# Reordering of the per-step software pipeline: query projection, query normalisation and transpose, and output-weight transposes inside each attention step

A Trainium2 kernel in raw Bass, reviewed for correctness before it was run.

## The reference

~~~python
import numpy as np
import jax
import jax.numpy as jnp
def _softmax(x, axis=-1):
    return jax.nn.softmax(x, axis=axis)
def _gelu(x):
    return jax.nn.gelu(x, approximate=True)
def _silu(x):
    return jax.nn.silu(x)
def _sigmoid(x):
    return jax.nn.sigmoid(x)
def _layernorm(x, axis=-1, eps=1e-05):
    m = jnp.mean(x, axis=axis, keepdims=True)
    v = jnp.var(x, axis=axis, keepdims=True)
    return (x - m) / jnp.sqrt(v + eps)
def _scatter_add(tgt, idx, src, axis=0):
    return tgt.at[idx].add(src)
def _segment_sum(src, seg, n):
    return jax.ops.segment_sum(src, seg, n)
kernel_name = 'mk_seq_preln_d1_jaxref_r8_961147'
def setup_inputs(seed: int=0):
    np.random.seed(seed)
    _w = jnp.asarray
    def _L0_attn_setup():
        import jax, jax.numpy as jnp
        import numpy as np
        import math
        B, S, DM = (1, 256, 512)
        H, HKV, HD = (32, 8, 128)
        EPS = 1e-06
        NEG_INF = -1e+30
        def _alibi_slopes(n_heads: int) -> np.ndarray:
            start = 2 ** (-2 ** (-(math.log2(n_heads) - 3)))
            return np.array([start * start ** i for i in range(n_heads)], dtype=np.float32)
        def _rmsnorm(t, w):
            tf = t.astype(jnp.float32)
            inv = jax.lax.rsqrt(jnp.mean(tf * tf, axis=-1, keepdims=True) + EPS)
            return (tf * inv * w).astype(t.dtype)
        key = jax.random.key(seed)
        ks = jax.random.split(key, 5)
        std = 0.02
        return {'x': jax.random.normal(ks[0], (B, S, DM), dtype=jnp.float32), 'Wq': jax.random.normal(ks[1], (H * HD, DM), dtype=jnp.float32) * std, 'Wk': jax.random.normal(ks[2], (HKV * HD, DM), dtype=jnp.float32) * std, 'Wv': jax.random.normal(ks[3], (HKV * HD, DM), dtype=jnp.float32) * std, 'Wo': jax.random.normal(ks[4], (H * HD, DM), dtype=jnp.float32).T * (std / math.sqrt(2 * 32)), 'q_norm_w': jnp.ones((HD,), dtype=jnp.float32), 'k_norm_w': jnp.ones((HD,), dtype=jnp.float32)}
    _L0_attn_in = _L0_attn_setup()
    def _L0_ffn_setup():
        import jax, jax.numpy as jnp
        import numpy as np
        ALPHA = 32
        R = 16
        SCALING = ALPHA / R
        key = jax.random.key(seed)
        k1, k2, k3, k4 = jax.random.split(key, 4)
        B_, S, D = (4, 256, 512)
        H, r, O = (8, R, 512)
        x = jax.random.normal(k1, (B_, S, D), dtype=jnp.float32)
        A = jax.random.normal(k2, (H, r, D), dtype=jnp.float32) * 0.02
        Bm = jax.random.normal(k3, (H, O, r), dtype=jnp.float32) * 0.02
        Wr = jax.random.normal(k4, (H, D), dtype=jnp.float32) * 0.02
        br = jnp.zeros((H,), dtype=jnp.float32)
        return {'x': x, 'A': A, 'B': Bm, 'Wr': Wr, 'br': br}
    _L0_ffn_in = _L0_ffn_setup()
    _d = {'L0_attn_x': _L0_attn_in['x'], 'L0_attn_Wq': _L0_attn_in['Wq'], 'L0_attn_Wk': _L0_attn_in['Wk'], 'L0_attn_Wv': _L0_attn_in['Wv'], 'L0_attn_Wo': _L0_attn_in['Wo'], 'L0_attn_q_norm_w': _L0_attn_in['q_norm_w'], 'L0_attn_k_norm_w': _L0_attn_in['k_norm_w'], 'L0_ffn_A': _L0_ffn_in['A'], 'L0_ffn_B': _L0_ffn_in['B'], 'L0_ffn_Wr': _L0_ffn_in['Wr'], 'L0_ffn_br': _L0_ffn_in['br']}
    _x0 = _d['L0_attn_x']
    _d['L0_attn_x'] = jax.random.normal(jax.random.fold_in(jax.random.key(seed), 1), (2, 1024, 512), dtype=_x0.dtype)
    del _x0
    return _d
def reference(L0_attn_x, L0_attn_Wq, L0_attn_Wk, L0_attn_Wv, L0_attn_Wo, L0_attn_q_norm_w, L0_attn_k_norm_w, L0_ffn_A, L0_ffn_B, L0_ffn_Wr, L0_ffn_br):
    def _L0_attn_ref(x, Wq, Wk, Wv, Wo, q_norm_w, k_norm_w):
        import jax, jax.numpy as jnp
        import numpy as np
        import math
        B, S, DM = (1, 256, 512)
        H, HKV, HD = (32, 8, 128)
        EPS = 1e-06
        NEG_INF = -1e+30
        def _alibi_slopes(n_heads: int) -> np.ndarray:
            start = 2 ** (-2 ** (-(math.log2(n_heads) - 3)))
            return np.array([start * start ** i for i in range(n_heads)], dtype=np.float32)
        def _rmsnorm(t, w):
            tf = t.astype(jnp.float32)
            inv = jax.lax.rsqrt(jnp.mean(tf * tf, axis=-1, keepdims=True) + EPS)
            return (tf * inv * w).astype(t.dtype)
        b, s, _ = x.shape
        G = H // HKV
        q = (x @ Wq.T).reshape(b, s, H, HD).transpose(0, 2, 1, 3)
        k = (x @ Wk.T).reshape(b, s, HKV, HD).transpose(0, 2, 1, 3)
        v = (x @ Wv.T).reshape(b, s, HKV, HD).transpose(0, 2, 1, 3)
        q = _rmsnorm(q, q_norm_w)
        k = _rmsnorm(k, k_norm_w)
        qg = q.reshape(b, HKV, G, s, HD)
        scores = jnp.einsum('bkgqd,bksd->bkgqs', qg, k) / math.sqrt(HD)
        slopes = jnp.asarray(_alibi_slopes(H)).reshape(HKV, G)
        pos = jnp.arange(s, dtype=jnp.float32)
        rel = pos[None, :] - pos[:, None]
        bias = jnp.where(rel > 0, NEG_INF, slopes[:, :, None, None] * rel)
        attn = jax.nn.softmax(scores + bias[None], axis=-1)
        out = jnp.einsum('bkgqs,bksd->bkgqd', attn, v)
        out = out.reshape(b, H, s, HD).transpose(0, 2, 1, 3).reshape(b, s, H * HD)
        return out @ Wo.T
    def _L0_ffn_ref(x, A, B, Wr, br):
        import jax, jax.numpy as jnp
        import numpy as np
        ALPHA = 32
        R = 16
        SCALING = ALPHA / R
        H = A.shape[0]
        router_logits = jnp.einsum('bsd,hd->bsh', x, Wr) + br
        scores = H * jax.nn.softmax(router_logits, axis=-1)
        low = jnp.einsum('bsd,hrd->bshr', x, A)
        out = jnp.einsum('bshr,hor,bsh->bso', low, B, scores)
        return SCALING * out
    x = L0_attn_x
    x = x + _L0_attn_ref(_layernorm(x, axis=-1), L0_attn_Wq, L0_attn_Wk, L0_attn_Wv, L0_attn_Wo, L0_attn_q_norm_w, L0_attn_k_norm_w)
    x = x + _L0_ffn_ref(_layernorm(x, axis=-1), L0_ffn_A, L0_ffn_B, L0_ffn_Wr, L0_ffn_br)
    return x
_drawn_inputs = setup_inputs
def setup_inputs(seed=0):
    import zlib
    import numpy as np
    out = dict(_drawn_inputs(seed))
    spreads = {'L0_attn_q_norm_w': (1.0, 0.6), 'L0_attn_k_norm_w': (1.0, 0.6), 'L0_ffn_br': (0.0, 0.1)}
    factors = {'L0_attn_Wq': 3.269, 'L0_attn_Wk': 3.268}
    for name, (base, spread) in spreads.items():
        noise = np.random.default_rng([zlib.crc32(name.encode()), seed]).standard_normal(out[name].shape)
        drawn = base * np.exp(spread * noise) if base else spread * noise
        out[name] = jnp.asarray(drawn.astype(out[name].dtype))
    for name, factor in factors.items():
        out[name] = (out[name] * factor).astype(out[name].dtype)
    return out
~~~

## The kernel before

This version passed the check below.

Parts that the change does not touch are left out, as marked.

~~~python
import itertools
import math
from contextlib import ExitStack
import numpy as np
import concourse.bass as bass
from concourse import mybir
ALU = mybir.AluOpType
ACT = mybir.ActivationFunctionType
F32 = mybir.dt.float32
F32R = mybir.dt.float32r
P = 128
LN_EPS = 1e-5
RMS_EPS = 1e-6
NEG_INF = -1e30
LORA_SCALING = 32 / 16
BIG = 3e38
def alibi_slopes(n_heads):
    start = 2 ** (-2 ** (-(math.log2(n_heads) - 3)))
    return np.array([start * start ** i for i in range(n_heads)], dtype=np.float32)
def attention_lora_block(nc, x, Wq, Wk, Wv, Wo, q_norm_w, k_norm_w, A, B, Wr, br, out):
    NB, S, DM = x.shape
    HD = q_norm_w.shape[0]
    H = Wq.shape[0] // HD
    NG = Wk.shape[0] // HD
    G = H // NG
    NE, RK, _ = A.shape
    NT = S // P
    C = DM // P
    W512 = G * HD
    assert HD == P and W512 == 512 and DM == 512 and NE * RK == P and S == 1024
    slopes = alibi_slopes(H)
    CARRIERS = 16
    RING = 3
    LAG = RING - 1
    def q_parts(s):
        return [("q_part", s, c) for c in range(C)] + [("square_q", s)]
    def step(s, following):
        more_q = range(1, NT + 2 if following else NT)
        n = s
        turn = [("turn", "p", s - 1, j) for j in range(n)]
        value = [("values", s - 1, j) for j in range(n)]
        middle = [[turn[j + LAG], value[j]] for j in range(n - LAG)]
        last = value[max(0, n - LAG):]
        m = len(middle)
        cuts = [0, (m + 2) // 3, (2 * m + 2) // 3, m]
        part = [sum(middle[cuts[i]:cuts[i + 1]], []) for i in range(3)]
        weights = [[], [], [], []]
        if s == 0:
            weights = [[("turn", "wo", 0), ("turn", "wo", 1)], [("turn", "wo", 2)], [("turn", "wo", 3)], []]
        if following and NT - 4 <= s < NT - 2:
            weights[1] = [("turn", "wkv", s - (NT - 4))]
        if following and s == NT - 2:
            weights = [[("turn", "wq", 0)], [("turn", "wq", 1)], [("turn", "wq", 2), ("turn", "wq", 3)], []]
        plan = [("scores", s, 0)]
        plan += [("y", s - 2)] if s >= 2 else []
        plan += weights[0] + [("exp", s, 0)] + turn[:1]
        plan += [("scores", s, 1)] + turn[1:LAG] + part[0][:2] + [("exp", s, 1)] + weights[1] + part[0][2:]
        plan += [("scores", s, 2), ("invert", s, 0)] + part[1][:2] + weights[2] + [("exp", s, 2)]
        plan += [("normalise", s, 0), ("normalise", s, 1)] + part[1][2:]
        plan += [("norm_q", s + 1)] if s + 1 in more_q else []
        plan += [("scores", s, 3)] + part[2][:2] + weights[3] + [("exp", s, 3)] + part[2][2:]
        plan += [("turn", "q", s + 1)] if s + 1 in more_q else []
        q = q_parts(s + 2) if s + 2 in more_q and s + 2 < NT + 2 - (s == NT - 1) else []
        plan += q[:1] + last[:-1] + q[1:2] + [("invert", s, 1), ("normalise", s, 2), ("normalise", s, 3)] + last[-1:]
        return plan + q[2:] + ([("inv_q", s + 2)] if q else [])
    def tail(following):
        n, s = NT, NT - 1
        turn = [("turn", "p", s, j) for j in range(n)]
        value = [("values", s, j) for j in range(n)]
        pair = [[turn[j + LAG], value[j]] for j in range(n - LAG)]
        if not following:
            return [("y", NT - 2)] + turn[:LAG] + sum(pair, []) + value[n - LAG:] + [("y", NT - 1)]
        plan = [("kv", 0), ("y", NT - 2)] + turn[:LAG] + [("kv", 1)] + pair[0] + pair[1] + [("kv", 2)]
        plan += pair[2] + [("kv", 3), ("inv_k",)] + pair[3] + [("table", 0)] + pair[4] + pair[5]
        plan += value[n - 2:] + [("norm_k",)] + q_parts(NT + 1)[:2] + [("split_v",)] + q_parts(NT + 1)[2:]
        return plan + [("inv_q", NT + 1), ("turn", "k", 0), ("turn", "k", 1), ("table", 1), ("y", NT - 1), ("table", 2), ("table", 3)]
    PREPARE = ([("turn", "wkv", i) for i in range(C // 2)] + [("turn", "wq", c) for c in range(C)]
               + [("table", 0)] + [("kv", i) for i in range(NT // 2)] + [("inv_k",)] + q_parts(NT) + [("inv_q", NT)]
               + [("norm_k",), ("turn", "k", 0), ("turn", "k", 1), ("split_v",), ("norm_q", NT), ("turn", "q", NT)]
               + q_parts(NT + 1) + [("inv_q", NT + 1)] + [("table", h) for h in range(1, G)])
    GROUP = sum((step(s, True) for s in range(NT)), []) + tail(True)
    LAST_GROUP = sum((step(s, False) for s in range(NT)), []) + tail(False)
    UNIT_X, UNIT_LOW, n = {}, {}, 0
    for i in range(NT + 3):
        if i < NT:
            UNIT_X[i], n = n, n + 1
        if 0 <= i - 3 < NT:
            UNIT_LOW[i - 3], n = n, n + 1
    def signals(kind):
        return tuple(sum(x[0] == kind for x in plan) for plan in (PREPARE, GROUP, LAST_GROUP))
    q_counts = tuple(sum(x[0] == "q_part" and x[2] == C - 1 for x in plan) for plan in (PREPARE, GROUP, LAST_GROUP))
    COUNTS = {
        "turned": (3, NT, *signals("turn"), 2 * NT),
        "hi_done": (0, NT, *signals("turn"), 0),
        "lo_done": (3, NT, *signals("turn"), 2 * NT),
        "ln_stats": (0, NT, 0, 0, 0, NT), "ln_moments": (0, NT, 0, 0, 0, NT), "ln_var_eps": (0, 2, 0, 0, 0, 2),
        "ln_rstd": (0, 2, 0, 0, 0, 2), "xn_ready": (0, NT, 0, 0, 0, NT),
        "bias_ready": (0, 0, *signals("table"), 0),
        "kv_full": (0, 0, *signals("kv"), 0), "kv_squares": (0, 0, *signals("kv"), 0),
        "kv_copied": (0, 0, *signals("kv"), 0),
        "k_sum_eps": (0, 0, *signals("inv_k"), 0), "k_inv": (0, 0, *signals("inv_k"), 0),
        "k_normed": (0, 0, *signals("norm_k"), 0),
        "v_hi_done": (0, 0, *signals("split_v"), 0), "v_lo_done": (0, 0, *signals("split_v"), 0),
        "q_full": (0, 0, *q_counts, 0), "q_squares": (0, 0, *q_counts, 0), "q_sum_eps": (0, 0, *q_counts, 0),
        "q_inv": (0, 0, *q_counts, 0), "q_normed": (0, 0, *signals("norm_q"), 0),
        "s_full": (0, 0, *signals("scores"), 0), "s_max": (0, 0, *signals("scores"), 0),
        "p_exp": (0, 0, *signals("exp"), 0), "p_inv": (0, 0, *signals("invert"), 0),
        "p_ready": (0, 0, *signals("normalise"), 0),
        "o_full": (0, 0, *signals("y"), 0), "o_hi": (0, 0, *signals("y"), 0), "o_lo": (0, 0, *signals("y"), 0),
        "y_full": (0, 0, *signals("y"), 0), "y_added": (0, 0, *signals("y"), 0),
        "f_full": (0, 0, 0, 0, 0, NT), "f_max": (0, 0, 0, 0, 0, NT), "f_exp": (0, 0, 0, 0, 0, NT),
        "f_inv": (0, 0, 0, 0, 0, NT), "f_gate": (0, 0, 0, 0, 0, NT), "f_low": (0, 0, 0, 0, 0, NT),
        "f_out": (0, 0, 0, 0, 0, NT), "f_added": (0, 0, 0, 0, 0, NT),
    }
    def batch_at(name, b):
        pro, ln, prep, grp, last, ffn = COUNTS[name]
        return b * (ln + prep + (NG - 1) * grp + last + ffn) + pro
    def ln_at(name, b):
        return batch_at(name, b)
    def prepare_at(name, b):
        return batch_at(name, b) + COUNTS[name][1]
    def group_at(name, b, g):
        pro, ln, prep, grp, last, ffn = COUNTS[name]
        return batch_at(name, b) + g * grp + (ln + prep)
    def ffn_at(name, b):
        pro, ln, prep, grp, last, ffn = COUNTS[name]
        return batch_at(name, b) + (ln + prep + (NG - 1) * grp + last)
    def units(plan):
        return {x[1:]: n for n, x in enumerate(x for x in plan if x[0] == "turn")}
    def piece(s, j):
        return s * (s + 1) // 2 + j
    def follow(work, plan):
        for kind, *what in plan:
            if kind in work:
                work[kind](*what)
    with ExitStack() as ctx:
        def sb(name, shape, dt=F32):
            return ctx.enter_context(nc.sbuf_tensor(name, shape, dt))
        def psum(name, shape):
            return ctx.enter_context(nc.psum_tensor(name, shape, F32))
        def sem(name):
            return ctx.enter_context(nc.semaphore(name))
        xnT_hi = sb("xnT_hi", [P, C, S], F32R)
        xnT_lo = sb("xnT_lo", [P, C, S], F32R)
        y = sb("y", [P, NT, DM])
        wqT_hi = sb("wqT_hi", [P, C, W512], F32R)
        wqT_lo = sb("wqT_lo", [P, C, W512], F32R)
        wkvT_hi = sb("wkvT_hi", [P, C, 2 * HD], F32R)
        wkvT_lo = sb("wkvT_lo", [P, C, 2 * HD], F32R)
        woT_hi = sb("woT_hi", [P, G, DM], F32R)
        woT_lo = sb("woT_lo", [P, G, DM], F32R)
        wq_raw = sb("wq_raw", [P, G, DM])
        wkv_raw = sb("wkv_raw", [P, 2, DM])
        wo_raw = sb("wo_raw", [P, C, W512])
        kT_hi = sb("kT_hi", [P, S], F32R)
        kT_lo = sb("kT_lo", [P, S], F32R)
        v_hi = sb("v_hi", [P, NT, HD], F32R)
        v_lo = sb("v_lo", [P, NT, HD], F32R)
        rel = sb("rel", [P, S])
        bias = sb("bias", [P, G, S])
        probs = sb("probs", [P, 2, G, S])
        qn = sb("qn", [P, G, HD])
        qT_hi = sb("qT_hi", [P, 2, G, P], F32R)
        qT_lo = sb("qT_lo", [P, 2, G, P], F32R)
        pT_hi = sb("pT_hi", [P, RING, G * P], F32R)
        pT_lo = sb("pT_lo", [P, RING, G * P], F32R)
        oT_hi = sb("oT_hi", [P, G, P], F32R)
        oT_lo = sb("oT_lo", [P, G, P], F32R)
        arT = sb("arT", [P, C, P + NE])
        bT = sb("bT", [P, DM])
        ident = sb("ident", [P, P])
        slope_row = sb("slope_row", [P, H])
        minus_half = sb("minus_half", [P, NT])
        ln_eps = sb("ln_eps", [P, NT // 2])
        rms_eps = sb("rms_eps", [P, NT])
        scratch = sb("scratch", [P, CARRIERS, 1])
        wq_norm = sb("wq_norm", [P, 1])
        wk_norm = sb("wk_norm", [P, 1])
        wk_scaled = sb("wk_scaled", [P, 1])
        br_row = sb("br_row", [P, NE])
        stats = sb("stats", [P, NT, 6])
        moments = sb("moments", [P, NT, 2])
        var_eps = sb("var_eps", [P, NT])
        rstd = sb("rstd", [P, NT])
        k_sum = sb("k_sum", [P, NT])
        k_sum_eps_t = sb("k_sum_eps_t", [P, NT])
        k_inv_t = sb("k_inv_t", [P, NT])
        q_sum = sb("q_sum", [P, G])
        q_sum_eps_t = sb("q_sum_eps_t", [P, G])
        q_inv_t = sb("q_inv_t", [P, G])
        neg_max = sb("neg_max", [P, 2, G])
        p_sum = sb("p_sum", [P, 2, G])
        p_inv_t = sb("p_inv_t", [P, 2, G])
        f_neg_max = sb("f_neg_max", [P, NT])
        f_sum = sb("f_sum", [P, NT])
        f_inv_t = sb("f_inv_t", [P, NT])
        slots = probs[:].rearrange("p a h s -> p (a h) s")
        kv_raw = probs[:, 0, 0:2, :].rearrange("p a (t d) -> p (a t) d", d=2 * HD)
        k_norm = probs[:, 0, 2, :].rearrange("p (t d) -> p t d", d=HD)
        x_normed = slots[:, :, 0:DM]
        x_turned = slots[:, :, DM:2 * DM]
        low_gated = bias[:, 0, :].rearrange("p (t n) -> p t n", n=P)
        low_turned = bias[:, 1, :].rearrange("p (t n) -> p t n", n=P)
        a_raw = slots[:, 0, 0:DM]
        wr_raw = slots[0:NE, 1, 0:DM]
        b_raw = slots[:, 2, 0:DM].rearrange("p (o h r) -> p o h r", o=C, r=RK)
        f_logits, f_weights, f_gates = (
            bias[:, 2, i * NT * NE:(i + 1) * NT * NE].rearrange("p (t n) -> p t n", n=NE) for i in range(3))
        s_ps = psum("s_ps", [P, 1024])
        turn_ps = [psum(f"turn_ps{i}", [P, 512]) for i in range(RING)]
        q_ps = psum("q_ps", [P, 512])
        o_ps = psum("o_ps", [P, 512])
        y_ps = psum("y_ps", [P, 512])
        sems = {name: sem(name) for name in COUNTS}
        ident_ready = sem("ident_ready")
        rel_ready = sem("rel_ready")
        tables_ready = sem("tables_ready")
        wk_scaled_ready = sem("wk_scaled_ready")
        pool_step = sem("pool_step")
        small_loaded = sem("small_loaded")
        ffn_loaded = sem("ffn_loaded")
        x_loaded = [sem(f"x_loaded{i}") for i in range(NT // 2)]
        wkv_loaded = sem("wkv_loaded")
        wq_loaded = sem("wq_loaded")
        wo_loaded = sem("wo_loaded")
        stored = sem("stored")
        block = ctx.enter_context(nc.Block())
        def run_plans(engine, run, b, with_group=False):
            def prepared(name):
                return prepare_at(name, b) + (COUNTS[name][2] - COUNTS[name][3])
            run(PREPARE, prepared, lambda name: prepare_at(name, b), *([0] if with_group else []))
            with engine.Fori(0, NG - 1) as g:
                run(GROUP, lambda name: group_at(name, b, g), lambda name: group_at(name, b, g),
                    *([g + 1] if with_group else []))
            run(LAST_GROUP, lambda name: group_at(name, b, NG - 1), lambda name: group_at(name, b, NG - 1),
                *([NG - 1] if with_group else []))
        @block.sync
        def _(sp):
            x_v = x.rearrange("b (t p) d -> b p t d", p=P)
            out_v = out.rearrange("b (t p) d -> b p t d", p=P)
            wq_v = Wq.rearrange("(g h p) d -> g p h d", h=G, p=P)
            wk_v = Wk.rearrange("(g p) d -> g p d", p=P)
            wv_v = Wv.rearrange("(g p) d -> g p d", p=P)
            wo_v = Wo.rearrange("(c p) (g n) -> g p c n", p=P, n=W512)
            def load_wqkv(g):
                sp.dma_start(wkv_raw[:, 0, :], wk_v[g]).then_inc(wkv_loaded, 16)
                sp.dma_start(wkv_raw[:, 1, :], wv_v[g]).then_inc(wkv_loaded, 16)
                sp.dma_start(wq_raw[:], wq_v[g]).then_inc(wq_loaded, 16)
            def load_wo(g):
                sp.dma_start(wo_raw[:], wo_v[g]).then_inc(wo_loaded, 16)
            wo_turned = units(GROUP)["wo", G - 1] + 1
            def load_next(b, g, following):
                sp.wait_ge(sems["turned"], group_at("turned", b, g))
                load_wqkv(following)
                sp.wait_ge(sems["turned"], group_at("turned", b, g) + wo_turned)
                load_wo(following)
            def load_x(b):
                for i in range(NT // 2):
                    sp.dma_start(y[:, 2 * i:2 * i + 2, :], x_v[b, :, 2 * i:2 * i + 2, :]).then_inc(x_loaded[i], 16)
            def store(b):
                for t in range(NT):
                    sp.wait_ge(sems["f_added"], ffn_at("f_added", b) + t + 1)
                    sp.dma_start(out_v[b, :, t, :], y[:, t, :]).then_inc(stored, 16)
            load_x(0)
            load_wqkv(0)
# ... lines 266 to 276 left out
        def _(act):
# ... lines 278 to 286 left out
            def high(base, unit, target, source, scale=None):
                act.wait_ge(sems["turned"], base + unit + 1)
                if scale is None:
                    nc.scalar.activation(target, source, ACT.Copy).then_inc(sems["hi_done"], 1)
                else:
                    nc.scalar.activation(target, source, ACT.Copy, scale=scale).then_inc(sems["hi_done"], 1)
            with act.Fori(0, NB) as b:
# ... lines 294 to 297 left out
                def run(plan, at, start):
                    unit_of = units(plan)
                    base = start("turned")
                    def turn(what, *which):
# ... lines 302 to 312 left out
                        elif what == "wq":
                            high(base, unit, wqT_hi[:, which[0], :], bank)
                        elif what == "wo":
                            high(base, unit, woT_hi[:, which[0], :], bank)
                    def exp(s, h):
                        n = s * G + h
                        L = (s + 1) * P
# ... lines 320 to 323 left out
                    def square_q(s):
                        act.wait_ge(sems["q_full"], at("q_full") + s - 1)
                        for h in range(G):
                            last = nc.scalar.activation(qn[:, h, :], q_ps[:, h * HD:(h + 1) * HD], ACT.Square,
                                                        accum_out=q_sum[:, h:h + 1])
                        last.then_inc(sems["q_squares"], 1)
                    def kv(i):
                        act.wait_ge(sems["kv_full"], start("kv_full") + i + 1)
                        for t in range(2):
                            last = nc.scalar.activation(k_norm[:, 2 * i + t, :], s_ps[:, 512 * (i % 2) + t * 2 * HD:][:, 0:HD],
                                                        ACT.Square, accum_out=k_sum[:, 2 * i + t:2 * i + t + 1])
                        last.then_inc(sems["kv_squares"], 1)
                    def split_v():
                        act.wait_ge(sems["kv_copied"], start("kv_copied") + NT // 2)
# ... lines 338 to 340 left out
                    def values(s, j):
                        if j == s:
                            act.wait_ge(sems["o_full"], at("o_full") + s + 1)
                            nc.scalar.activation(oT_hi[:].rearrange("p h n -> p (h n)"), o_ps[:],
                                                 ACT.Copy).then_inc(sems["o_hi"], 1)
                    follow({"turn": turn, "exp": exp, "square_q": square_q, "kv": kv, "split_v": split_v,
                            "values": values}, plan)
                run_plans(act, run, b)
# ... lines 349 to 353 left out
        def _(pool):
# ... lines 355 to 375 left out
            with pool.Fori(0, NB) as b:
                layer_norm(lambda name: ln_at(name, b))
                def run(plan, at, start, g):
                    def inv_q(s):
                        n = at("q_sum_eps") + s - 2
                        pool.wait_ge(sems["q_squares"], at("q_squares") + s - 1)
# ... lines 382 to 386 left out
                    def normalise(s, h):
                        L = (s + 1) * P
# ... lines 389 to 393 left out
                    def table(h):
# ... lines 395 to 398 left out
                        nc.gpsimd.tensor_tensor(bias[:, h, :], rel[:],
                                                slope_row[:, bass.ds(g * G + h, 1)].to_broadcast((P, S)),
                                                ALU.mult).then_inc(sems["bias_ready"], 1)
                    follow({"inv_q": inv_q, "inv_k": inv_k, "normalise": normalise, "table": table}, plan)
                run_plans(pool, run, b, True)
                layer_norm(lambda name: ffn_at(name, b))
        @block.vector
        def _(dve):
# ... lines 407 to 409 left out
            for h in range(H):
                last = nc.vector.memset(slope_row[:, h:h + 1], float(slopes[h]))
            last.then_inc(tables_ready, 1)
            dve.wait_ge(small_loaded, 48)
            carriers = itertools.count()
# ... lines 415 to 439 left out
            def low(base, unit, target, source, high, scale=None):
                dve.wait_ge(sems["hi_done"], base + unit + 1)
                if scale is None:
                    nc.vector.tensor_tensor(target, source, high.bitcast(F32), ALU.subtract).then_inc(sems["lo_done"], 1)
                else:
                    nc.vector.scalar_tensor_tensor(target, source, scale, high.bitcast(F32), ALU.mult,
                                                   ALU.subtract).then_inc(sems["lo_done"], 1)
            with dve.Fori(0, NB) as b:
# ... lines 448 to 456 left out
                def run(plan, at, start):
                    unit_of = units(plan)
                    base = start("hi_done")
                    def turn(what, *which):
# ... lines 461 to 476 left out
                        elif what == "wq":
                            low(base, unit, wqT_lo[:, which[0], :], bank, wqT_hi[:, which[0], :])
                        elif what == "wo":
                            low(base, unit, woT_lo[:, which[0], :], bank, woT_hi[:, which[0], :])
                    def scores(s, h):
                        n = s * G + h
                        L = (s + 1) * P
# ... lines 484 to 486 left out
                        alone()
                        at_col = 512 * (h % 2) if L <= 512 else 0
                        nc.vector.tensor_tensor_reduce(
                            out=probs[:, s % 2, h, 0:L], in0=s_ps[:, at_col:at_col + L], in1=bias[:, h, S - L:S],
                            scale=-1.0, scalar=BIG, op0=ALU.add, op1=ALU.min,
                            accum_out=neg_max[:, s % 2, h:h + 1]).then_inc(sems["s_max"], 1)
                    def invert(s, i):
                        n = s * G + 2 * i + 1
                        dve.wait_ge(sems["p_exp"], at("p_exp") + n + 1)
                        nc.vector.reciprocal(p_inv_t[:, s % 2, 2 * i:2 * i + 2],
                                             p_sum[:, s % 2, 2 * i:2 * i + 2]).then_inc(sems["p_inv"], 1)
                    def norm_q(s):
                        dve.wait_ge(sems["q_inv"], at("q_inv") + s - 1)
                        nc.vector.tensor_tensor(qn[:], q_ps[:].rearrange("p (h d) -> p h d", h=G),
# ... lines 501 to 523 left out
                    def add_y(s):
                        dve.wait_ge(sems["y_full"], at("y_full") + s + 1)
                        nc.vector.tensor_tensor(y[:, s, :], y_ps[:], y[:, s, :], ALU.add).then_inc(sems["y_added"], 1)
                    follow({"turn": turn, "scores": scores, "invert": invert, "norm_q": norm_q, "kv": kv, "norm_k": norm_k,
                            "split_v": split_v, "values": values, "y": add_y}, plan)
                run_plans(dve, run, b)
                def fat(name):
                    return ffn_at(name, b)
                def y_ready(t):
                    if t == 0:
# ... lines 534 to 567 left out
        def _(pe):
            def turn(base, unit, sources, start_free=None):
# ... lines 570 to 572 left out
                for i, source in enumerate(sources):
                    last = nc.tensor.transpose(turn_ps[unit % RING][0:source.shape[1], i * width:(i + 1) * width],
                                               source, ident[0:width, 0:width])
                last.then_inc(sems["turned"], 1)
            def split_product(target, pairs, start=True, stop=True):
                for i, ((a_hi, a_lo), (b_hi, b_lo)) in enumerate(pairs):
                    for k, (a, m) in enumerate(((a_hi, b_hi), (a_hi, b_lo), (a_lo, b_hi))):
                        last = nc.tensor.matmul(target, a, m, start=start and i == 0 and k == 0,
                                                stop=stop and i == len(pairs) - 1 and k == 2)
                return last
            pe.wait_ge(ident_ready, 1)
            pe.wait_ge(ffn_loaded, 16 * (2 + C))
# ... lines 585 to 587 left out
            with pe.Fori(0, NB) as b:
# ... lines 589 to 592 left out
                def run(plan, at, start, g):
# ... lines 594 to 596 left out
                    def turn_what(what, *which):
# ... lines 598 to 615 left out
                        elif what == "wq":
                            if which[0] == 0:
                                pe.wait_ge(wq_loaded, 16 * ready)
                            sources = [wq_raw[:, h, which[0] * P:(which[0] + 1) * P] for h in range(G)]
                        elif what == "wo":
                            if which[0] == 0:
                                pe.wait_ge(wo_loaded, 16 * (ready if plan is LAST_GROUP else ready - 1))
                            sources = [wo_raw[:, c, which[0] * P:(which[0] + 1) * P] for c in range(C)]
                        turn(base, unit, sources)
                    def q_part(s, c):
                        if c == 0:
                            if plan is PREPARE and s == NT:
                                pe.wait_ge(sems["lo_done"], base + unit_of["wq", C - 1] + 1)
                            elif plan is GROUP and s == NT:
                                pe.wait_ge(sems["lo_done"], base + unit_of["wq", C - 1] + 1)
                            if not (plan is PREPARE and s == NT):
                                pe.wait_ge(sems["q_normed"], at("q_normed") + s - 1)
                        tok = slice(s % NT * P, (s % NT + 1) * P)
                        last = split_product(q_ps[:], [((xnT_hi[:, c, tok], xnT_lo[:, c, tok]), (wqT_hi[:, c, :], wqT_lo[:, c, :]))],
                                             start=c == 0, stop=c == C - 1)
                        if c == C - 1:
                            last.then_inc(sems["q_full"], 1)
                    def scores(s, h):
                        L = (s + 1) * P
                        n = s * G + h
                        if h == 0 and s == 0:
                            pe.wait_ge(sems["lo_done"], base)
                        elif h == 0:
# ... lines 644 to 648 left out
                        for c in range(0, L, 512):
                            w = min(512, L - c)
                            at_col = 512 * (h % 2) if L <= 512 else c
                            last = split_product(s_ps[:, at_col:at_col + w],
                                                 [((qT_hi[:, s % 2, h, :], qT_lo[:, s % 2, h, :]),
                                                   (kT_hi[:, c:c + w], kT_lo[:, c:c + w]))])
                        last.then_inc(sems["s_full"], 1)
                    def kv(i):
                        if i == 0 and plan is PREPARE:
                            pe.wait_ge(sems["lo_done"], base + unit_of["wkv", C // 2 - 1] + 1)
                        elif i == 0:
# ... lines 660 to 662 left out
                        for t in range(2):
                            tok = slice((2 * i + t) * P, (2 * i + t + 1) * P)
                            col = 512 * (i % 2) + t * 2 * HD
                            last = split_product(s_ps[:, col:col + 2 * HD],
                                                 [((xnT_hi[:, c, tok], xnT_lo[:, c, tok]), (wkvT_hi[:, c, :], wkvT_lo[:, c, :]))
                                                  for c in range(C)])
                        last.then_inc(sems["kv_full"], 1)
                    def values(s, j):
                        if s == 0:
                            pe.wait_ge(sems["v_lo_done"], at("v_lo_done"))
                        r = piece(s, j) % RING
                        pe.wait_ge(sems["lo_done"], base + unit_of["p", s, j] + 1)
                        last = split_product(o_ps[:], [((v_hi[:, j, :], v_lo[:, j, :]), (pT_hi[:, r, :], pT_lo[:, r, :]))],
                                             start=j == 0, stop=j == s)
                        if j == s:
                            last.then_inc(sems["o_full"], 1)
                    def y_product(s):
                        pe.wait_ge(sems["o_lo"], at("o_lo") + s + 1)
                        if s == 0:
                            pe.wait_ge(sems["lo_done"], base + unit_of["wo", G - 1] + 1)
                        else:
                            pe.wait_ge(sems["y_added"], at("y_added") + s)
                        split_product(y_ps[:], [((oT_hi[:, h, :], oT_lo[:, h, :]), (woT_hi[:, h, :], woT_lo[:, h, :]))
                                                for h in range(G)]).then_inc(sems["y_full"], 1)
                    follow({"turn": turn_what, "q_part": q_part, "scores": scores, "kv": kv, "values": values,
                            "y": y_product}, plan)
                run_plans(pe, run, b, True)
                def fat(name):
                    return ffn_at(name, b)
                for i in range(NT + 4):
                    if i < NT:
                        pe.wait_ge(sems["xn_ready"], fat("xn_ready") + i + 1)
                        turn(fat("lo_done"), UNIT_X[i], [x_normed[:, i, c * P:(c + 1) * P] for c in range(C)])
                    if 0 <= i - 1 < NT:
# ... lines 697 to 700 left out
                        for c in range(C):
                            last = nc.tensor.matmul((q_ps, o_ps)[t % 2][:, 0:P + NE], x_turned[:, t, c * P:(c + 1) * P],
                                                    arT[:, c, :], start=c == 0, stop=c == C - 1)
                        last.then_inc(sems["f_full"], 1)
                    if 0 <= i - 3 < NT:
                        t = i - 3
# ... lines 707 to 714 left out
_INS = ["L0_attn_x", "L0_attn_Wq", "L0_attn_Wk", "L0_attn_Wv", "L0_attn_Wo", "L0_attn_q_norm_w", "L0_attn_k_norm_w",
        "L0_ffn_A", "L0_ffn_B", "L0_ffn_Wr", "L0_ffn_br"]
def kernel(**inputs):
# ... lines 718 to 721 left out
    for name in _INS:
        a = np.ascontiguousarray(inputs[name])
        arrays[f"in_{name}"] = a
        args.append(nc.dram_tensor(f"in_{name}", a.shape, mybir.dt.from_np(a.dtype), kind="ExternalInput").ap())
    shape = inputs["L0_attn_x"].shape
    args.append(nc.dram_tensor("out_0", shape, F32, kind="ExternalOutput").ap())
    attention_lora_block(nc, *args)
    return run_bass_kernel_spmd(nc, [arrays], core_ids=[0]).results[0]["out_0"]
~~~

## The change

The change rearranges the plan that `step` builds and all engines follow. It normalises and transposes the next query tile early in a step, which frees `q_ps` sooner, so the four query-projection chunks of the tile after that can be spread between the score products instead of bunching at the end. The output-weight transposes of step 0 are spread out in the same way, with the last two moved to the end of the step. The set of operations is meant to stay the same, with semaphore counts and transpose unit numbers still derived from the plan.

~~~diff
--- before.py
+++ after.py
@@ -45,25 +45,26 @@
         cuts = [0, (m + 2) // 3, (2 * m + 2) // 3, m]
         part = [sum(middle[cuts[i]:cuts[i + 1]], []) for i in range(3)]
         weights = [[], [], [], []]
         if s == 0:
-            weights = [[("turn", "wo", 0), ("turn", "wo", 1)], [("turn", "wo", 2)], [("turn", "wo", 3)], []]
+            weights = [[("turn", "wo", 0)], [], [("turn", "wo", 1)], [("turn", "wo", 2), ("turn", "wo", 3)]]
         if following and NT - 4 <= s < NT - 2:
             weights[1] = [("turn", "wkv", s - (NT - 4))]
         if following and s == NT - 2:
             weights = [[("turn", "wq", 0)], [("turn", "wq", 1)], [("turn", "wq", 2), ("turn", "wq", 3)], []]
+        q = q_parts(s + 2) if s + 2 in more_q and s < NT - 1 else []
+        norm_q = [("norm_q", s + 1)] if s + 1 in more_q else []
+        turn_q = [("turn", "q", s + 1)] if s + 1 in more_q else []
+        now = [[], [], q[:2], q[2:]] if s == NT - 2 else [q[:1], q[1:2], q[2:3], q[3:]]
         plan = [("scores", s, 0)]
         plan += [("y", s - 2)] if s >= 2 else []
-        plan += weights[0] + [("exp", s, 0)] + turn[:1]
-        plan += [("scores", s, 1)] + turn[1:LAG] + part[0][:2] + [("exp", s, 1)] + weights[1] + part[0][2:]
-        plan += [("scores", s, 2), ("invert", s, 0)] + part[1][:2] + weights[2] + [("exp", s, 2)]
+        plan += weights[0] + [("exp", s, 0)] + turn[:1] + norm_q
+        plan += [("scores", s, 1)] + turn[1:LAG] + turn_q + part[0][:2] + [("exp", s, 1)] + weights[1] + part[0][2:] + now[0]
+        plan += [("scores", s, 2), ("invert", s, 0)] + part[1][:2] + now[1] + weights[2] + [("exp", s, 2)]
         plan += [("normalise", s, 0), ("normalise", s, 1)] + part[1][2:]
-        plan += [("norm_q", s + 1)] if s + 1 in more_q else []
-        plan += [("scores", s, 3)] + part[2][:2] + weights[3] + [("exp", s, 3)] + part[2][2:]
-        plan += [("turn", "q", s + 1)] if s + 1 in more_q else []
-        q = q_parts(s + 2) if s + 2 in more_q and s + 2 < NT + 2 - (s == NT - 1) else []
-        plan += q[:1] + last[:-1] + q[1:2] + [("invert", s, 1), ("normalise", s, 2), ("normalise", s, 3)] + last[-1:]
-        return plan + q[2:] + ([("inv_q", s + 2)] if q else [])
+        plan += [("scores", s, 3)] + part[2][:2] + [("exp", s, 3)] + part[2][2:] + last[:-1] + now[2]
+        plan += [("invert", s, 1), ("normalise", s, 2), ("normalise", s, 3)] + last[-1:] + now[3]
+        return plan + weights[3] + ([("inv_q", s + 2)] if q else [])
     def tail(following):
         n, s = NT, NT - 1
         turn = [("turn", "p", s, j) for j in range(n)]
         value = [("values", s, j) for j in range(n)]
~~~

## The check

The check is the build for the chip, then a run in the instruction-level simulator with its race detector on. The run must end, and the outputs must be finite and agree with the reference within bounds. The ways it can end:

A. it passes
B. a data race: two accesses to the same memory (SBUF, PSUM or DRAM) that nothing orders, a PSUM bank conflict among them
C. a semaphore race: a wait that different increments can meet, or an increment or clear that is not ordered with a wait and can change what the wait sees
D. deadlock or hang: instructions wait on each other for ever, whether the build finds the cycle, the simulator stops, or the run times out
E. NaN or inf turns up in an output or on the way
F. wrong values: finite, but they differ from the reference by more than the check allows
G. a read of memory that was never written or still holds another tile's data, or an access out of bounds
H. the build refuses the kernel: no space, an operand or instruction that the hardware rules do not allow, or a check of the builder such as low-precision accumulation
I. the chip stops the program with an error

## The review, before the run

Only `step` changes. `COUNTS`, `units(plan)` and `wo_turned` are computed from the plans, so the questions are completeness, order-dependent hazards and waits that were only implied by the old order.

**Completeness.** `q_parts` has 5 items. `now` covers all of them in both forms: `q[:1], q[1:2], q[2:3], q[3:]`, and `q[:2], q[2:]` for s = 6. `part[0..2]`, `last`, every `weights` entry, `norm_q` and `turn_q` each appear once. The new condition `s < NT - 1` selects the same steps as before: 0..6 in GROUP and 0..5 in LAST_GROUP. Counts stay at 8 `norm_q` and 8 `q_full` per GROUP, and 7 and 6 in the last group.

**`q_ps`.** `q_part(s+2, 0)` waits `q_normed >= at + s + 1`, which is `norm_q(s+1)`, now earlier in the same step. `norm_q(s+1)` waits `at("q_inv") + s`, the `inv_q(s+1)` that closes step s-1. For s = 0 that is the group base, met by the tail or PREPARE. ACT's `square_q` reads only after `q_full`, so no two engines share the bank at once.

**`qn`.** `square_q(s+2)` overwrites it with squares. The reader at risk is the PE transpose of q(s+1). `turn_q` precedes `now[0]` on PE, so `q_full` comes after those reads. The next `norm_q` follows through `q_squares` and `q_inv`. `q_sum` and `q_inv_t` follow the same chain.

**`qT` slots.** q(s+1) now lands while scores(s, 2..3) still run, but in slot (s+1)%2; those scores read s%2. The slot's old readers, scores(s-1, ·), precede the transposes on PE, and ACT's write waits `turned`. At s = 7, q(8) goes to slot 0 and the scores read slot 1.

**New wq.** In step 6, `wq` 2 and 3 are turned before `now[2]`. `q_part(8, 0)` also waits `lo_done` for `unit_of["wq", C - 1]`. The last user of the old weights, q_part(7), is in step 5.

**wo.** Step 0 units become wo0=0, q1=1, wo1=2, wo2=3, wo3=4, identical in GROUP and LAST_GROUP. SP's reload of `wo_raw` therefore waits for base+5, after every reader. `y_product(0)` runs in step 2 and waits for wo3's `lo_done`. DVE order places that after the previous group's final `add_y`. The old `woT` readers precede the turns on PE.

**`turn_ps` and `pT` rings.** Unit numbers follow the new order on all three engines. `turn[j+3]` still follows `value[j]` on PE, across step borders too, because `last` completes within the step.

**Deadlock.** Every visible wait names an item earlier in the plan, or an earlier stage of the same item, except those on DMA loads and those outside the plans. On DVE, `norm_q` sits before scores(s, 1) and waits only on step s-1. On PE, `turn_q` waits on that `norm_q`. `invert(s, 0)` still follows `exp(s, 1)`, and `invert(s, 1)` follows `exp(s, 3)`. No cycle appears.

**PSUM accumulation.** `q_ps` stays open across transposes, scores and values, but these target other banks. The Trainium skill's PSUM page limits a start flag's clearing to its own bank, so the partial sum survives. Chunk order and arithmetic are unchanged, so the numerics are too.

**Least trusted place.** `s_ps` reuse. Formerly q(s+1)'s low part on DVE came after scores(s, 3), so a `lo_done` wait on q also proved `s_ps` was drained. It now comes before scores(s, 2). PE's scores(s+1, 0), or kv(0) in the tail, would race if it relied on that alone. The deciding waits are not shown. A separate `s_max` semaphore exists, and with L > 512 head 1 needs such a wait on PE anyway, since nothing else shown frees `s_ps` between heads 0 and 1. An explicit wait for head 0 and kv(0) is therefore likely.

Chances: A 0.79, B 0.11, C 0.01, D 0.03, E 0.01, F 0.03, G 0.01, H 0.01, I 0.00.

Forecast: A

## The result

The version passed the check.

## An earlier try

An earlier version of this change deadlocked:

~~~text
DeadlockException: Deadlock detected!
simulate(): machine quiescent with 12 timeline(s) still parked — deadlock:
  core 0 I-1379: parked on SemWait { wait: SyncWait { sync_type: semaphore, id: 125, ant_name: Some("p_inv"), wait_mode: sem_ge_reg, wait_value: None, wait_reg: Some("Pool_tmp_1376") }, receive_overhead_ns: 35 }
  core 0 I-1380: parked on DeviceAcquire { device: Engine { engine: Pool, component: WAIT_STAGE }, role: OTHER, parts: DeviceParts { mask: 65535, mode: 0 } }
  core 0 I-1382: parked on DeviceAcquire { device: Engine { engine: Pool, component: WAIT_STAGE }, role: OTHER, parts: DeviceParts { mask: 65535, mode: 0 } }
  core 0 I-2221: parked on SemWait { wait: SyncWait { sync_type: semaphore, id: 122, ant_name: Some("s_full"), wait_mode: sem_ge_reg, wait_value: None, wait_reg: Some("DVE_tmp_2218") }, receive_overhead_ns: 7 }
  core 0 I-2222: parked on DeviceAcquire { device: Engine { engine: DVE, component: WAIT_STAGE }, role: OTHER, parts: DeviceParts { mask: 65535, mode: 0 } }
  core 0 I-2224: parked on DeviceAcquire { device: Engine { engine: DVE, component: WAIT_STAGE }, role: OTHER, parts: DeviceParts { mask: 65535, mode: 0 } }
[cut]
~~~

From that version to this one:

~~~diff
--- before.py
+++ after.py
@@ -48,26 +48,27 @@
         if s == 0:
             weights = [[("turn", "wo", 0)], [], [("turn", "wo", 1)], [("turn", "wo", 2), ("turn", "wo", 3)]]
         if following and NT - 4 <= s < NT - 2:
             weights[1] = [("turn", "wkv", s - (NT - 4))]
         if following and s == NT - 2:
             weights = [[("turn", "wq", 0)], [("turn", "wq", 1)], [("turn", "wq", 2), ("turn", "wq", 3)], []]
         q = q_parts(s + 2) if s + 2 in more_q and s < NT - 1 else []
         norm_q = [("norm_q", s + 1)] if s + 1 in more_q else []
         turn_q = [("turn", "q", s + 1)] if s + 1 in more_q else []
+        now = [[], [], q[:2], q[2:]] if s == NT - 2 else [q[:1], q[1:2], q[2:3], q[3:]]
         plan = [("scores", s, 0)]
         plan += [("y", s - 2)] if s >= 2 else []
         plan += weights[0] + [("exp", s, 0)] + turn[:1] + norm_q
-        plan += [("scores", s, 1)] + turn[1:LAG] + turn_q + part[0][:2] + [("exp", s, 1)] + weights[1] + part[0][2:] + q[:1]
-        plan += [("scores", s, 2), ("invert", s, 0)] + part[1][:2] + q[1:2] + weights[2] + [("exp", s, 2)]
+        plan += [("scores", s, 1)] + turn[1:LAG] + turn_q + part[0][:2] + [("exp", s, 1)] + weights[1] + part[0][2:] + now[0]
+        plan += [("scores", s, 2), ("invert", s, 0)] + part[1][:2] + now[1] + weights[2] + [("exp", s, 2)]
         plan += [("normalise", s, 0), ("normalise", s, 1)] + part[1][2:]
-        plan += [("scores", s, 3)] + part[2][:2] + [("exp", s, 3)] + part[2][2:] + last[:-1] + q[2:3]
-        plan += [("invert", s, 1), ("normalise", s, 2), ("normalise", s, 3)] + last[-1:] + q[3:]
+        plan += [("scores", s, 3)] + part[2][:2] + [("exp", s, 3)] + part[2][2:] + last[:-1] + now[2]
+        plan += [("invert", s, 1), ("normalise", s, 2), ("normalise", s, 3)] + last[-1:] + now[3]
         return plan + weights[3] + ([("inv_q", s + 2)] if q else [])
     def tail(following):
         n, s = NT, NT - 1
         turn = [("turn", "p", s, j) for j in range(n)]
         value = [("values", s, j) for j in range(n)]
         pair = [[turn[j + LAG], value[j]] for j in range(n - LAG)]
         if not following:
             return [("y", NT - 2)] + turn[:LAG] + sum(pair, []) + value[n - LAG:] + [("y", NT - 1)]
         plan = [("kv", 0), ("y", NT - 2)] + turn[:LAG] + [("kv", 1)] + pair[0] + pair[1] + [("kv", 2)]
~~~

## Which parts matter

Each of these was run through the same check:

- the change without its part at lines 49 to 49 (from `weights = [[("turn", "wo", 0), ("turn", "wo", 1)], [("turn", "wo", 2)]`) of the kernel before: passed the check
- the change without its part at lines 54 to 65 (from `plan = [("scores", s, 0)]`) of the kernel before: passed the check

## Why

**Step 6 of GROUP decides it, and the earlier try shows the margin.** The two versions differ only in `now`. For every s except `NT - 2` the slices are the same. LAST_GROUP has no query parts in step 6, because 8 is not in its `more_q`. So the move of q_part(8, ·) within step 6 of GROUP is all that turned a deadlock into a pass.

PE's code order in that step of the earlier try, from `step(6, True)`, was: turn wq0, turn p(5,0), scores(6,1), turn p(5,1), turn q(7), turn p(5,2), turn wq1, turn p(5,3), **q_part(8,0)**, scores(6,2), turn p(5,4), q_part(8,1), **turn wq2, turn wq3**. Scores(6,0) and y(4), which come first, all values, and what follows wq3 are left out of this list.

The first chunk waits with `pe.wait_ge(sems["lo_done"], base + unit_of["wq", C - 1] + 1)`. Call wq0's unit u. Then wq1 is u+5, p(5,3) is u+6 and wq3 is u+9. The wait asks for base+u+10. PE has by then issued units only up to u+6, so `lo_done` can reach at most base+u+7.

The waiter, q_part(8,0), stands earlier on PE than the holder, the wq3 transpose. PE therefore waits for its own later instruction.

The tool lines agree. In code order, DVE has scores(6,2) before invert(6,0), and Pool's normalise(6,0) needs that invert. DVE is parked on `s_full` and Pool on `p_inv`. PE's own line is cut, so its parking place is worked out from the code.

In the present version `now = [[], [], q[:2], q[2:]] if s == NT - 2` puts q_part(8,0) after `weights[2]` and after scores(6,3). By then PE has issued wq3, and DVE can finish its low part without anything later from PE.

**Early normalisation.** q_part(s+2, 0) waits for `q_normed` of tile s+1. `turn[:1] + norm_q` puts norm_q on DVE before scores(s,1), and PE's chunk comes after scores(s,1). Had norm_q stayed after scores(s,2) on DVE, with the chunk before scores(s,2) on PE, PE and DVE would have waited on each other (not run).

**`qn`.** It is both the source of the q transpose and the dump target of `square_q`. `turn_q` precedes the last chunk on PE, and `act.wait_ge(sems["q_full"], at("q_full") + s - 1)` holds ACT until that chunk is done. Placing `turn_q` after `now[3]` would let ACT overwrite `qn` before the transpose read it (not run).

**Output weights.** Step 0's transposes become units 0, 2, 3 and 4, with the q transpose at 1. SP's reload uses `wo_turned = units(GROUP)["wo", G - 1] + 1`, which becomes 5 by itself. A hard-coded count would have gone stale (not run).

The runs with a part left out show that neither half needs the other to pass this check. The old `wo` spread with the new plan passed, and the new spread with the old plan passed.

**Not settled.** The pass shows that `s_ps` is safely reused at the next scores(·,0) and at kv(0), and part of the reason is printed. In steps 5 to 7 PE's last `values` item waits for the low part of p(s-1,s-1), which DVE does after scores(s,3), so kv(0) after step 7 and scores(·,0) of steps 6 and 7 are covered. For scores(·,0) of steps 1 to 5 the waits are among the lines left out. No run shows whether the new order is faster.

## On a chip

The simulated run with its race detector found the accesses ordered, but no chip run is shown. The Trainium skill's PSUM page says the hardware does not arbitrate two engines in one bank and quadrant, so the new interleaving of DVE, ACT and PE on `q_ps` and `s_ps` rests on chip on the same semaphores. The speed the reordering gains or loses there rests on nothing shown.

## The review in hindsight

The forecast was right. The deciding step was "Every visible wait names an item earlier in the plan, or an earlier stage of the same item", together with the check that "In step 6, `wq` 2 and 3 are turned before `now[2]`".

That second check, with the first chunk placed in `now[2]`, is what separates this version from the one that deadlocked. The review filed it under fresh weight data, however, and did not say that the special form of `now` for s == NT - 2 exists to keep PE from waiting on its own later transpose. Working the uniform slices through step 6 would have shown the wait needing base+u+10 against at most base+u+7.

The place named as least trusted, `s_ps` reuse after q's low part moved earlier, was a sound suspicion. For scores(s+1,0) the old order did give that indirect proof, and the explicit waits for head 0 in steps 1 to 7 are among the lines left out. For kv(0), and after steps 5 and 6, the printed wait in `values` for p(s-1,s-1) already gives a proof that the review did not use. The pass closes the suspicion for this run, and the review weighted it modestly. The unit count for `wo` (0, then 2, 3, 4, with the reload waiting for base+5) was worked out correctly.

## What to carry to other kernels

When work is moved earlier in a plan shared by all engines, list for each moved item the counter value it waits for and the value reachable from what its own engine has already issued. An engine can deadlock on a transpose it issues later itself. Check the irregular steps separately: here only the step that also transposes the new query weights broke under uniform slicing. Counts and unit numbers derived from the plan follow a reorder by themselves, but whether a wait can be met at its new place does not.
